# A change to a kernel

A Trainium2 kernel in Tile. Each change is traced through the code before it is run; then its result is given, and at the end why.

## The inputs

The reference program's inputs, by name, type and shape:

~~~text
x: float32 [625, 512]
src: int32 [20625]
dst: int32 [20625]
edge_type_4: int32 [20625]
edge_weight: float32 [20625]
L0_gnn_W_self: float32 [512, 512]
L0_gnn_b_self: float32 [512]
L0_gnn_W_rel: float32 [4, 512, 512]
L0_gnn_b_rel: float32 [4, 512]
L0_gnn_ln1_g: float32 [512]
L0_gnn_ln1_b: float32 [512]
L0_gnn_ln2_g: float32 [512]
L0_gnn_ln2_b: float32 [512]
L0_gnn_W_ffn1: float32 [512, 1024]
L0_gnn_b_ffn1: float32 [1024]
L0_gnn_W_ffn2: float32 [1024, 512]
L0_gnn_b_ffn2: float32 [512]
~~~

## The kernel

This version passes the check below. Parts that the changes do not touch are left out, as marked.

~~~python
from contextlib import ExitStack
import math
import concourse.bass as bass
import concourse.tile as tile
from concourse import mybir
from concourse.masks import make_identity
from concourse._compat import with_exitstack
F32 = mybir.dt.float32
F32R = mybir.dt.float32r
I32 = mybir.dt.int32
BF16 = mybir.dt.bfloat16
AF = mybir.ActivationFunctionType
ALU = mybir.AluOpType
P = 128
class EdgePlan:
    def __init__(self, n_nodes, n_tiles, n_free, nb):
        per_node = 1.0 + n_free / n_nodes
        def edge_of(node, sign):
            q = min(node, n_nodes) / n_nodes
            return node * per_node + sign * (4.0 * math.sqrt(n_free * q * (1.0 - q)) + 1.0)
        self.window = []
        for j in range(n_tiles):
            lo = max((n for n in range(n_nodes) if edge_of(n, 1) <= j * P), default=0)
            hi = min((n for n in range(n_nodes) if edge_of(n, -1) > j * P + P - 1), default=n_nodes)
            self.window.append((lo, hi))
        self.s1, self.s8 = round(P / per_node), round(8 * P / per_node)
        starts = [self.s8 * (j // 8) + self.s1 * (j % 8) for j in range(n_tiles)]
        self.base = min(w[0] - s for w, s in zip(self.window, starts))
# ... lines 29 to 34 stand in the diff
    N, D = out.shape
    R = w_rel.shape[0]
    F = w_ffn1.shape[1]
    NT = edges.shape[2]
    NB = -(-N // P)
    NP = NB * P
    KD = D // P
    KF = F // P
    EPS = 1e-5
    ep = EdgePlan(N, NT, n_edges - N, NB)
    plan = ep.blocks
    NC = R * NB
    HOTS = 4
    OUTER = (0, NB - 1)
    tiles_of = {b: [j for j in range(NT) if plan[j] == [b]] for b in OUTER}
    outer = [(b, tiles_of[b][0], len(tiles_of[b])) for b in OUTER]
    def window(b, j):
        return max(ep.window[j][0], b * P), min(ep.window[j][1], (b + 1) * P)
    PE, DVE, ACT = mybir.EngineType.PE, mybir.EngineType.DVE, mybir.EngineType.Activation
    const = ctx.enter_context(tc.tile_pool(name="const", bufs=1))
    work = ctx.enter_context(tc.tile_pool(name="work", bufs=2))
    dram = ctx.enter_context(tc.tile_pool(name="dram", bufs=1, space=bass.MemoryType.DRAM))
    ps = ctx.enter_context(tc.tile_pool(name="ps", bufs=4, space=bass.MemoryType.PSUM))
    ps_acc = ctx.enter_context(tc.tile_pool(name="ps_acc", bufs=3, space=bass.MemoryType.PSUM))
    ps_one = ctx.enter_context(tc.tile_pool(name="ps_one", bufs=1, space=bass.MemoryType.PSUM))
    early_stack = ctx.enter_context(ExitStack())
    early = early_stack.enter_context(tc.tile_pool(name="early", bufs=1))
    xs = const.tile([P, NB, D], F32, name="xs")
# ... lines 63 to 66 left out
    bf1 = const.tile([P, KF], F32, name="bf1")
    w1_sb = const.tile([P, KD, F], F32, name="w1_sb")
    w2_sb = const.tile([P, KF, D], F32, name="w2_sb")
# ... lines 70 to 75 left out
        for k0, k1 in ks:
# ... lines 77 to 80 left out
        nc.sync.dma_start(to, bass.AP(tensor=rows_in.tensor, offset=rows_in.offset + n0,
                                      ap=[[0, P], [1, n1 - n0]]))
# ... lines 83 to 94 left out
    def later_loads(r):
        if r == 0:
            load_wr(2)
            nc.sync.dma_start(ws_sb, w_self.rearrange("(k p) n -> p k n", p=P))
            nc.sync.dma_start(bf1, bf1_in)
# ... lines 100 to 102 left out
        if r == 2:
            nc.sync.dma_start(w2_sb, w_ffn2.rearrange("(k p) n -> p k n", p=P))
    bself_bc, g1_bc, b1_bc, g2_bc, b2_bc, bf2_bc = (
        rows[:, i * D:(i + 1) * D] for i in range(6))
    zeros = const.tile([P, D], BF16, name="zeros")
    nc.vector.memset(zeros, 0.0)
    ident = const.tile([P, P], F32, name="ident")
    make_identity(nc, ident)
    ones = const.tile([P, 1], F32, name="ones")
    nc.vector.memset(ones, 1.0)
    gelu_of = const.tile([P, 1], F32, name="gelu_of")
    half = const.tile([P, 1], F32, name="half")
    nc.vector.memset(half, -0.5)
    rs_col = const.tile([P, 1], F32, name="rs_col")
    nc.vector.memset(rs_col, -8192.0)
    node_row = const.tile([P, NP], F32, name="node_row")
# ... lines 119 to 125 stand in the diff
        mv = work.tile([P, 2], F32, tag="mv", name=f"mv_{name}", bufs=HOTS)
        nc.vector.bn_aggr(mv, st)
        t = work.tile([P, 3], F32, tag="rs", name=f"rs_{name}", bufs=HOTS)
# ... lines 129 to 155 stand in the diff
        rstd = rsqrt_pow(t, False)
        nb_ = work.tile([P, 1], F32, tag="nb", name=f"nb_{i}", bufs=4)
        nc.vector.tensor_scalar(nb_, mean, rstd, -1.0, op0=ALU.mult, op1=ALU.mult)
        for c in (slice(0, D // 2), slice(D // 2, D)) if i == 0 else (slice(0, D),):
            nc.scalar.activation(z[:, i, c], xs[:, i, c], AF.Relu, bias=nb_, scale=rstd)
    table = dram.tile([R * NP, D], F32, name="table")
    KEPT = 5
    kept = {}
    def table_rows(r, i, between=None):
        p = ps.tile([P, D], F32, tag="ps", name=f"pt_{r}_{i}")
        for k in range(KD):
            if k == KD // 2 and between:
                between()
            nc.tensor.matmul(p, hT[:, k, i * P:(i + 1) * P], wr_sb[r][:, k, :],
                             start=(k == 0), stop=(k == KD - 1))
        c = r * NB + i
        if c >= NC - KEPT:
            m = kept[c] = const.tile([P, D], F32, name=f"m_{c}")
        else:
            m = early.tile([P, D], F32, tag="msg", name=f"m_{c}", bufs=3)
        nc.vector.tensor_add(m, p, brel_bc[:, r * D:(r + 1) * D])
        row0 = r * NP + i * P
        nc.sync.dma_start(table[row0:row0 + P, :], m)
    def self_part(i):
        p = []
        def half_of(k0):
            if k0 == 0:
                p.append(ps.tile([P, D], F32, tag="ps", name=f"pz_{i}"))
# ... lines 184 to 193 stand in the diff
    wgt = ed[:, 3, :].bitcast(F32)
    row_i = const.tile([P, NT], I32, name="row_i")
    n_out = const.tile([1, 1], I32, name="n_out")
    lim = early.tile([P, 4, NT], F32, name="lim")
    limits = []
    for j in range(NT):
        b0, b1 = plan[j][0], plan[j][-1]
        limits.append(window(b0, j) if b0 == b1 and b0 in OUTER else (b0 * P, (b1 + 1) * P))
    def set_limits(a):
        j0 = 0
        for j in range(1, NT + 1):
            if j == NT or limits[j][a] != limits[j0][a]:
                nc.gpsimd.memset(lim[:, a, j0:j], float(limits[j0][a]))
                j0 = j
    def edge_columns():
        nc.vector.scalar_tensor_tensor(row_i, typ_f, float(NP), src_f, op0=ALU.mult, op1=ALU.add)
    def count_outside():
        nc.vector.tensor_tensor(lim[:, 0, :], dst_f, lim[:, 0, :], op=ALU.is_lt)
        nc.vector.tensor_tensor(lim[:, 1, :], dst_f, lim[:, 1, :], op=ALU.is_ge)
        nc.vector.tensor_scalar(lim[:, 3, :], lim[:, 2, :], float(ep.width), None, op0=ALU.is_ge)
        nc.vector.tensor_scalar(lim[:, 2, :], lim[:, 2, :], 0.0, None, op0=ALU.is_lt)
        cnt = const.tile([P, 1], F32, name="cnt")
        nc.vector.reduce_sum(cnt, lim.rearrange("p a t -> p (a t)"), axis=mybir.AxisListType.X)
        def total():
            pcnt = ps.tile([P, D], F32, tag="ps", name="pcnt")
            nc.tensor.matmul(pcnt[0:1, 0:1], cnt, ones, start=True, stop=True)
            nc.vector.tensor_copy(n_out, pcnt[0:1, 0:1])
        return total
    NE = sum(n for _, _, n in outer)
    GW = D // NC
    outer_tiles = [(b, j) for b, j0, n in outer for j in range(j0, j0 + n)]
    bank_of = []
    for b, j in outer_tiles:
        lo, hi = window(b, j)
# ... lines 228 to 232 left out
    key = early.tile([P, 3, NE], F32, name="key")
    sums_w = {}
# ... lines 235 to 238 left out
    def outer_columns():
# ... lines 240 to 242 left out
        for b, j0, n in outer:
            to, at = slice(k, k + n), slice(j0, j0 + n)
# ... lines 245 to 253 left out
        for _, j0, n in outer:
            to, at = slice(k, k + n), slice(j0, j0 + n)
# ... lines 256 to 261 left out
    def empty_bank(k):
        b, n0, n1 = bank_of[k]
        p, t = bank[-1], early.tile([P, D], F32, tag="sum", name=f"sum_{b}_{n0}", bufs=3)
        if b not in sums_w:
            sums_w[b] = const.tile([P, NC, P], F32, name=f"sums_w{b}")
# ... lines 267 to 279 left out
        end = bank_of[k + 1][1] if k + 1 < NE and bank_of[k + 1][0] == b else n1
# ... lines 281 to 285 left out
    def outer_hots(k0, n):
        oh = early.tile([P, 2, P], F32, tag="os", name=f"os_{k0}", bufs=2)
# ... lines 288 to 291 left out
        for k in range(k0, k0 + n):
            b, j = outer_tiles[k]
            lo, hi = window(b, j)
            if first_of_bank(k):
                hi = bank_of[k][2]
            for part in range(2):
                nc.scalar.activation(ohw[:, k - k0, part, :], oh[:, k - k0, :], AF.Copy,
                                     scale=w2[:, part, k:k + 1].bitcast(F32))
            ow = early.tile([P, GW * NC], F32R, tag="od", name=f"od_{k}", bufs=OD)
# ... lines 301 to 304 left out
    def outer_sums(k0, n, ohw, ows):
        for k, ow in zip(range(k0, k0 + n), ows):
            _, n0, n1 = bank_of[k]
            lo, hi = window(*outer_tiles[k])
            last = k + 1 == NE or first_of_bank(k + 1)
            if first_of_bank(k):
                bank.append(ps_acc.tile([P, D], F32, tag="acc", name=f"bank_{k}"))
            for part in range(2):
                start = part == 0 and first_of_bank(k)
                end = n1 if start else hi
# ... lines 315 to 318 left out
    rdeg = const.tile([P, NB], F32, name="rdeg")
    W = ep.width
# ... lines 321 to 323 left out
    dst_mod = const.tile([P, NT], F32, name="dst_mod")
# ... lines 325 to 340 left out
    def degree_hots(j0, nj, rel, row_w, w3):
        oc = work.tile([P, nj, W], BF16, tag="oc", name=f"oc_{j0}", bufs=HOTS)
        nc.vector.tensor_tensor(oc, rel[:, j0:j0 + nj].unsqueeze(2).to_broadcast([P, nj, W]),
                                row_w.unsqueeze(1).to_broadcast([P, nj, W]), op=ALU.is_equal)
        return j0, nj, oc, w3
    pdeg = {}
    def degree_sums(j0, nj, oc, w3):
        for j in range(j0, j0 + nj):
            s = ep.starts[j]
            lo, hi = max(s, 0), min(s + W, NP)
            for q in range(lo // D, (hi - 1) // D + 1):
                a, z_ = max(lo, q * D), min(hi, (q + 1) * D)
                if q not in pdeg:
                    pool, tag = (ps_one, "one") if q == 0 else (ps, "ps")
                    pdeg[q] = pool.tile([P, D], F32, tag=tag, name=f"pdeg_{q}")
                    nc.tensor.matmul(pdeg[q][:3, :], zeros[:, :3], zeros, start=True, stop=False)
                last = j == NT - 1 or ep.starts[j + 1] >= (q + 1) * D
                nc.tensor.matmul(pdeg[q][:3, a - q * D:z_ - q * D], w3[:, j, :], oc[:, j - j0, a - s:z_ - s],
                                 start=False, stop=last)
    dg = const.tile([3, NP], F32, name="dg")
    def degree_end():
        for q, p in pdeg.items():
            n = min(D, NP - q * D)
            nc.vector.tensor_copy(dg[:, q * D:q * D + n], p[:3, :n])
        def spread_rows():
            pr = ps.tile([P, D], F32, tag="ps", name="pr")
            for b in range(NB):
                nc.tensor.matmul(pr[:, b:b + 1], dg[:, b * P:(b + 1) * P], ones[:3, :], start=True, stop=True)
# ... lines 369 to 445 stand in the diff
        nc.sync.dma_start(out[b * P:b * P + whole, c], o[:whole, c])
# ... lines 447 to 457 stand in the diff
    for _, _, n in outer:
        groups += [(k + a, min(2, n - a)) for a in range(0, n, 2)]
        k += n
    with tc.manual_schedule(engines={PE, DVE, ACT, mybir.EngineType.Pool}):
        stats = variance(xs[:, 0, :], "x0")
        def next_norm(i):
            nonlocal stats
            if i < NB:
                pre_norm(i, *stats)
            if i + 1 < NB:
                stats = variance(xs[:, i + 1, :], f"x{i + 1}")
        warm = ps_one.tile([P, D], F32, tag="one", name="warm")
        for _ in range(WARM):
            nc.tensor.matmul(warm, zeros[:, :P], zeros, start=True, stop=True)
        next_norm(0)
        hots, hots_1, made = [], [], 0
# ... lines 474 to 477 left out
        for r in range(R):
            for i in range(NB):
# ... lines 480 to 482 left out
                table_rows(r, i, next_transposed if r == 0 and i + 1 < NB else None)
# ... lines 484 to 487 left out
                for _ in range(2):
                    if (r, i) >= (0, 2) and groups:
                        hots_1.append(outer_hots(*groups.pop(0)))
                if (r, i) == (0, NB - 1):
                    set_limits(1)
                if (r, i) == (1, 0):
                    nc.scalar.activation(gelu_of, ones, AF.Gelu)
                if (r, i) == (2, 0):
                    edge_columns()
                    cols = degree_columns()
                if r == 3:
                    nc.vector.tensor_add(z[:, i, :], z[:, i, :], bself_bc)
                    nc.vector.tensor_add(xs[:, i, :], xs[:, i, :], b2_bc)
                if (r, i) == (3, 0):
                    for g_bc in (g1_bc, g2_bc):
                        nc.vector.tensor_scalar(g_bc, g_bc, 1.0 / RS, None, op0=ALU.mult)
                if hots and (r, i) > (2, 2):
                    degree_sums(*hots.pop(0))
                if r >= 2 and i > 0 and made < len(chunks):
                    hots.append(degree_hots(*chunks[made], *cols))
                    made += 1
                if (r, i) == (2, NB - 1):
                    total_outside = count_outside()
            later_loads(r)
        for made_ in hots_1:
            outer_sums(*made_)
        for made_ in hots:
            degree_sums(*made_)
# ... lines 516 to 664 stand in the diff
        nc.vector.memset(z, 0.0)
        with tc.For_i(0, NT, 1) as j:
            gi = const.tile([P, 1], I32, name="gi")
            nc.vector.tensor_copy(gi, row_i[:, bass.ds(j, 1)])
# ... lines 669 to 675 stand in the diff
            go = const.tile([P, NP], F32, tag="T", name="go")
            nc.vector.tensor_scalar(go, node_row, gw[:, 0:1], gw[:, 1:2],
                                    op0=ALU.is_equal, op1=ALU.mult)
            pd = ps.tile([P, D], F32, tag="ps", name="pd")
            for b in range(NB):
                pg = ps_one.tile([P, D], F32, tag="one", name=f"pg{b}")
                nc.tensor.matmul(pg[:NG], go[:, b * NG:(b + 1) * NG], gm, start=True, stop=True)
                nc.vector.tensor_add(z[:NG, b, :], z[:NG, b, :], pg[:NG])
                nc.tensor.matmul(pd[:NG, b:b + 1], go[:, b * NG:(b + 1) * NG], ones, start=True, stop=True)
            nc.vector.tensor_add(dg[:NG], dg[:NG], pd[:NG, :NB])
        nc.vector.tensor_scalar(dg, dg, 1.0, None, op0=ALU.max)
        nc.vector.reciprocal(dg, dg)
        with tc.For_i(0, NB, 1) as b:
            zb = edge.tile([P, D], F32, tag="ms", name="zb", bufs=MS)
            nc.sync.dma_start(zb, z_kept[bass.ds(b * NG, P), :])
            xb = edge.tile([P, D], F32, tag="ms", name="xb", bufs=MS)
            nc.sync.dma_start(xb, x[bass.ds(b * NG, P), :])
            nc.vector.tensor_add(xb, xb, b2_bc)
            rd = work.tile([P, 1], F32, tag="rd", name="rd")
            nc.vector.tensor_copy(rd, dg[:, bass.ds(b, 1)])
# ... lines 696 to 710 stand in the diff
_OUTS = [((625, 512), "float32")]
def kernel(**inputs):
    import numpy as _np
    import concourse.bacc as _bacc
    from concourse.bass_utils import run_bass_kernel_spmd as _run
    nc = _bacc.Bacc("TRN2", target_bir_lowering=False, num_devices=1)
    a = {k: _np.ascontiguousarray(v) for k, v in inputs.items()}
    n_nodes = a["x"].shape[0]
    n_edges = a["src"].shape[0]
    nt = -(-n_edges // P)
    def tiled(v, fill):
        v = _np.concatenate([v, _np.full(nt * P - n_edges, fill, v.dtype)])
        return v.reshape(nt, P).T
    edges = _np.ascontiguousarray(_np.stack([
        tiled(a["src"], 0), tiled(a["dst"], n_nodes - 1), tiled(a["edge_type_4"], 0),
        tiled(a["edge_weight"], 0).view(_np.int32)], axis=1))
    x = _np.concatenate([a["x"], _np.zeros((-n_nodes % P, a["x"].shape[1]), a["x"].dtype)])
    rows = _np.concatenate([a[k].reshape(-1) for k in _ROWS])[None]
    bf1 = _np.ascontiguousarray(a["L0_gnn_b_ffn1"].reshape(-1, P).T)
    arrays, args = {}, []
    for name, v in [("x", x), ("edges", edges), *((k, a[k]) for k in _WS), ("rows", rows), ("bf1", bf1)]:
        arrays[f"in_{name}_dram"] = v
        args.append(nc.dram_tensor(f"in_{name}_dram", v.shape, mybir.dt.from_np(v.dtype), kind="ExternalInput").ap())
    for i, (shape, dtype) in enumerate(_OUTS):
        dt = mybir.dt.from_np(_np.dtype(dtype))
        args.append(nc.dram_tensor(f"out_{i}_dram", shape, dt, kind="ExternalOutput").ap())
# ... lines 737 to 740 left out
~~~

## The check

Each version is built for the chip and then run in the instruction-level simulator with its race detector on. The run must end, and the outputs must be finite and agree with the reference within bounds. A version can fail by a data race, a semaphore race, a deadlock, NaN or inf, wrong values, a read of memory that it has not written, or a refusal by the build. The simulator fills memory that was never written with NaN and refuses most reads of bytes that still belong to an earlier tile. Tile gives a tile its slot at its first write; tiles of one tag take their slots in the order in which the code first writes them, while other ready work may be reordered; a deadlock over slots is found when the kernel is built.

## Change 1, to the kernel above

~~~diff
--- before.py
+++ after.py
@@ -29,6 +29,62 @@
         self.width = max(w[1] - s for w, s in zip(self.window, starts)) - self.base
         self.starts = [s + self.base for s in starts]
         self.blocks = [[b for b in range(nb) if lo < (b + 1) * P and hi > b * P] for lo, hi in self.window]
+class Plan:
+    class Op:
+        pass
+    def __init__(self, buffers):
+        self.buffers, self.ops = dict(buffers), []
+    def op(self, engine, us, fn, after=(), take=(), give=(), lag=0.08, rank=None, order=False):
+        o = Plan.Op()
+        o.engine, o.us, o.fn, o.take, o.give, o.lag, o.rank = engine, us, fn, list(take), list(give), lag, rank
+        if engine == "PE":
+            o.lag = max(lag, 0.25)
+        o.after = [(a, a.us if order and a.engine == engine else a.us + (0.0 if a.engine == engine == "PE" else a.lag))
+                   for a in after if a is not None]
+        o.n, o.at, o.nexts = len(self.ops), None, []
+        for a, _ in o.after:
+            a.nexts.append(o)
+        self.ops.append(o)
+        return o
+    def emit(self):
+        for o in reversed(self.ops):
+            o.tail = o.us + o.lag + max((b.tail for b in o.nexts), default=0.0)
+        order = self.times()
+        for o in order:
+            if o.fn:
+                o.fn()
+    def times(self):
+        left, order, t = list(self.ops), [], 0.0
+        free, buffers, back = {"POOL": 3.8}, dict(self.buffers), []
+        key = lambda o: (o.rank if o.rank else (4, -o.tail), o.n)
+        while left:
+            for e in [e for e in back if e[0] <= t + 1e-6]:
+                back.remove(e)
+                buffers[e[1]] += 1
+            can = {}
+            for o in left:
+                if free.get(o.engine, 0.0) > t + 1e-6 or any(buffers[k] < o.take.count(k) for k in o.take):
+                    continue
+                if any(a.at is None or a.at + d > t + 1e-6 for a, d in o.after):
+                    continue
+                if o.engine not in can or key(o) < key(can[o.engine]):
+                    can[o.engine] = o
+            for o in can.values():
+                if any(buffers[k] < o.take.count(k) for k in o.take):
+                    continue
+                o.at = t
+                for k in o.take:
+                    buffers[k] -= 1
+                back += [(t + o.us + o.lag, k) for k in o.give]
+                free[o.engine] = t + o.us
+                left.remove(o)
+                order.append(o)
+            if not can:
+                times = [e[0] for e in back] + list(free.values())
+                times += [max(a.at + d for a, d in o.after) for o in left
+                          if o.after and all(a.at is not None for a, _ in o.after)]
+                t = min(x for x in times if x > t + 1e-6)
+        return order
 @with_exitstack
 def gnn_layer(ctx, tc, x, edges, w_self, w_rel, w_ffn1, w_ffn2, rows_in, bf1_in, out, n_edges):
     nc = tc.nc
@@ -119,7 +175,7 @@
     nc.gpsimd.iota(node_row, pattern=[[1, NP]], base=0, channel_multiplier=0,
                    allow_small_or_imprecise_dtypes=True)
     def variance(in_, name):
-        st = work.tile([P, 6], F32, tag="bn", name=f"st_{name}")
+        st = work.tile([P, 6], F32, tag="bn", name=f"st_{name}", bufs=HOTS)
         nc.vector.bn_stats(st, in_)
         return aggregate(st, name)
     def aggregate(st, name):
@@ -129,27 +185,20 @@
         nc.vector.tensor_scalar(t[:, 0:1], mv[:, 1:2], EPS, None, op0=ALU.add)
         return mv[:, 0:1], t
     RS = -8192.0
-    def rsqrt_scaled(t):
-        v, y, a = (t[:, j:j + 1] for j in range(3))
-        nc.vector.tensor_scalar(y.bitcast(I32), v.bitcast(I32), 1, None, op0=ALU.logical_shift_right)
-        nc.vector.tensor_scalar(y.bitcast(I32), y.bitcast(I32), -1.0, float(0x5F3759DF),
-                                op0=ALU.mult, op1=ALU.add)
-        for three in (3.0, 12.0, 768.0):
-            nc.vector.scalar_tensor_tensor(a, y, v, y, op0=ALU.mult, op1=ALU.mult)
-            nc.vector.scalar_tensor_tensor(y, a, three, y, op0=ALU.subtract, op1=ALU.mult)
-        return y
     def rsqrt_pow(t, scale):
         v, y = t[:, 0:1], t[:, 1:2]
         nc.gpsimd.tensor_tensor(y, v, half, op=ALU.pow)
         if scale:
             nc.gpsimd.tensor_tensor(y, y, rs_col, op=ALU.mult)
         return y
-    def transposed(dest, in_, i, name):
-        n = dest.shape[1]
+    def turn(in_, name, n=KD):
         p = ps.tile([P, KD, P], F32, tag="ps", name=f"tp_{name}")
         for k in range(n):
             nc.tensor.transpose(p[:, k, :], in_[:, k * P:(k + 1) * P], ident)
-        nc.scalar.copy(dest[:, :, i * P:(i + 1) * P], p[:, :n, :])
+        return p
+    def transposed(dest, in_, i, name):
+        n = dest.shape[1]
+        nc.scalar.copy(dest[:, :, i * P:(i + 1) * P], turn(in_, name, n)[:, :n, :])
     z = const.tile([P, NB, D], F32, name="z")
     hT = const.tile([P, KD, NP], F32, tag="T", name="hT")
     def pre_norm(i, mean, t):
@@ -184,10 +233,10 @@
             for k in range(k0, k0 + KD // 2):
                 nc.tensor.matmul(p[0], hT[:, k, i * P:(i + 1) * P], ws_sb[:, k, :],
                                  start=(k == 0), stop=(k == KD - 1))
-            if k0 > 0:
-                nc.vector.tensor_add(z[:, i, :], p[0], z[:, i, :])
-                nc.sync.dma_start(z_kept[i * P:(i + 1) * P, :], z[:, i, :])
-        return [lambda k0=k0: half_of(k0) for k0 in range(0, KD, KD // 2)]
+        def done():
+            nc.vector.tensor_add(z[:, i, :], p[0], z[:, i, :])
+            nc.sync.dma_start(z_kept[i * P:(i + 1) * P, :], z[:, i, :])
+        return (lambda: half_of(0)), (lambda: half_of(KD // 2)), done
     z_kept = dram.tile([NP, D], F32, name="z_kept")
     fl = const.tile([P, 3, NT], F32, name="fl")
     src_f, dst_f, typ_f = fl[:, 0, :], fl[:, 1, :], fl[:, 2, :]
@@ -369,77 +418,101 @@
             nc.vector.tensor_scalar(rdeg, pr[:, :NB], 1.0, None, op0=ALU.max)
             nc.vector.reciprocal(rdeg, rdeg)
         return spread_rows
-    def outer_products():
-        order = list(range(NC - KEPT, NC)) + list(range(NC - KEPT))
-        def load(i):
-            if i < NC:
-                kept[order[i]] = edge.tile([P, D], F32, tag="tr", name=f"tr_{i}", bufs=LA)
-                nc.sync.dma_start(kept[order[i]], table[order[i] * P:(order[i] + 1) * P, :])
-        def step(i):
-            if i == 0:
-                for i_ in range(LA):
-                    load(KEPT + i_)
-            for b in OUTER:
-                if i == 0:
-                    pool, tag = (ps_acc, "acc") if b == 0 else (ps_one, "one")
-                    acc[b,] = pool.tile([P, D], F32, tag=tag, name=f"acc{b}")
-                nc.tensor.matmul(acc[b,], sums_w[b][:, order[i], :], kept[order[i]],
-                                 start=(i == 0), stop=(i == NC - 1))
-            if i >= KEPT:
-                load(i + LA)
-        return [(1.72, 0.0, lambda i=i: step(i)) for i in range(NC)]
-    def first_norm(zi, name, pool_pow=False):
-        mean, t = variance(zi, f"z{name}")
-        a = work.tile([P, D], F32, tag="ow", name=f"za_{name}", bufs=HOTS)
-        nc.vector.scalar_tensor_tensor(a, zi, mean, g1_bc, op0=ALU.subtract, op1=ALU.mult)
-        rstd = rsqrt_pow(t, True) if pool_pow else rsqrt_scaled(t)
-        x1 = work.tile([P, D], F32, tag="ow", name=f"x1_{name}", bufs=HOTS)
-        nc.vector.scalar_tensor_tensor(x1, a, rstd, b1_bc, op0=ALU.mult, op1=ALU.add)
-        nc.vector.tensor_add(zi, x1, bf2_bc)
-        return x1
-    def feed_forward(x1T_b, gT, members, name, halves=False):
+    def rsqrt_steps(box, first):
+        def col(j):
+            return box["t"][:, j:j + 1]
+        def guess():
+            v, y = col(0), col(1)
+            nc.vector.tensor_scalar(y.bitcast(I32), v.bitcast(I32), 1, None, op0=ALU.logical_shift_right)
+            nc.vector.tensor_scalar(y.bitcast(I32), y.bitcast(I32), -1.0, float(0x5F3759DF),
+                                    op0=ALU.mult, op1=ALU.add)
+        def improve(three):
+            v, y, a = col(0), col(1), col(2)
+            nc.vector.scalar_tensor_tensor(a, y, v, y, op0=ALU.mult, op1=ALU.mult)
+            nc.vector.scalar_tensor_tensor(y, a, three, y, op0=ALU.subtract, op1=ALU.mult)
+        return [("r0", "DVE", 0.36, guess, [first])] + [
+            (f"r{i + 1}", "DVE", 0.40, lambda three=three: improve(three), [f"r{i}"])
+            for i, three in enumerate((3.0, 12.0, 768.0))]
+    def first_norm(zi, name, got, pool_pow=False):
+        def stats_():
+            got["st"] = work.tile([P, 6], F32, tag="bn", name=f"st_z{name}", bufs=HOTS)
+            nc.vector.bn_stats(got["st"], zi)
+        def mean_():
+            got["mean"], got["t"] = aggregate(got["st"], f"z{name}")
+        def centred():
+            got["a"] = edge.tile([P, D], F32, tag="ow", name=f"za_{name}", bufs=OW)
+            nc.vector.scalar_tensor_tensor(got["a"], zi, got["mean"], g1_bc, op0=ALU.subtract, op1=ALU.mult)
+        def scaled():
+            got["x1"] = edge.tile([P, D], F32, tag="ow", name=f"x1_{name}", bufs=OW)
+            nc.vector.scalar_tensor_tensor(got["x1"], got["a"], got["t"][:, 1:2], b1_bc, op0=ALU.mult, op1=ALU.add)
+        def bias():
+            nc.vector.tensor_add(zi, got["x1"], bf2_bc)
+        rs = [("r3", "POOL", 1.2, lambda: rsqrt_pow(got["t"], True), ["mean"])] if pool_pow else \
+            rsqrt_steps(got, "mean")
+        return [("st", "DVE", 0.68, stats_, []), ("mean", "DVE", 0.36, mean_, ["st"])] + rs + [
+            ("a", "DVE", 0.70, centred, ["mean"]), ("x1", "DVE", 0.72, scaled, ["a", "r3"]),
+            ("bias", "DVE", 0.66, bias, ["x1"])]
+    def feed_forward(x1T_b, box, members, name, halves=False):
         H = 5 * D // 8
         nn = members[-1][0].stop
+        pus = {}
         def up(f):
-            pu = ps.tile([P, D], F32, tag="ps", name=f"pu_{name}_{f}")
+            pu = pus[f] = ps.tile([P, D], F32, tag="ps", name=f"pu_{name}_{f}")
             for k in range(KD):
                 nc.tensor.matmul(pu[:, :nn], w1_sb[:, k, f * P:(f + 1) * P], x1T_b[:, k, :nn],
                                  start=(k == 0), stop=(k == KD - 1))
-            nc.scalar.activation(gT[:, f, :nn], pu[:, :nn], AF.Gelu, bias=bf1[:, f:f + 1])
+        def act(f):
+            nc.scalar.activation(box["gT"][:, f, :nn], pus[f][:, :nn], AF.Gelu, bias=bf1[:, f:f + 1])
         def down(i):
             at, zi, xi, store = members[i]
             n = at.stop - at.start
             cols = [slice(0, H), slice(H, D)] if halves else [slice(0, D)]
-            st = []
+            po, got = {}, {}
             def part(h, f0, f1):
                 c = cols[h]
                 w = c.stop - c.start
                 if f0 == 0:
-                    st.append(ps.tile([P, D], F32, tag="ps", name=f"po_{name}_{i}_{h}"))
-                po = st[-1]
+                    po[h] = ps.tile([P, D], F32, tag="ps", name=f"po_{name}_{i}_{h}")
                 for f in range(f0, f1):
-                    nc.tensor.matmul(po[:n, :w], gT[:, f, at], w2_sb[:, f, c], start=(f == 0), stop=(f == KF - 1))
-                if f1 < KF:
-                    return
+                    nc.tensor.matmul(po[h][:n, :w], box["gT"][:, f, at], w2_sb[:, f, c],
+                                     start=(f == 0), stop=(f == KF - 1))
+            def summed(h):
+                c = cols[h]
                 if h == 0:
-                    st[:] = [work.tile([P, D], F32, tag="ow", name=f"y_{name}_{i}", bufs=HOTS),
-                             work.tile([P, 2, 6], F32, tag="bn", name=f"st_y{name}_{i}"), po]
+                    got["y"] = edge.tile([P, D], F32, tag="ow", name=f"y_{name}_{i}", bufs=OW)
+                    got["st"] = work.tile([P, 2, 6], F32, tag="bn", name=f"st_y{name}_{i}", bufs=HOTS)
                     if n < P:
-                        nc.vector.tensor_copy(st[0], zi)
-                y, bn = st[:2]
-                nc.vector.tensor_add(y[:n, c], po[:n, :w], zi[:n, c])
-                nc.vector.bn_stats(bn[:, h, :], y[:, c])
-                if h == len(cols) - 1:
-                    mean, t = aggregate(bn[:, :len(cols), :], f"y{name}_{i}")
-                    a = work.tile([P, D], F32, tag="ow", name=f"ya_{name}_{i}", bufs=HOTS)
-                    nc.vector.scalar_tensor_tensor(a, y, mean, g2_bc, op0=ALU.subtract, op1=ALU.mult)
-                    rstd = rsqrt_scaled(t)
-                    for c in cols:
-                        nc.vector.scalar_tensor_tensor(y[:, c], a[:, c], rstd, xi[:, c], op0=ALU.mult, op1=ALU.add)
-                        store(y, c)
+                        nc.vector.tensor_copy(got["y"], zi)
+                nc.vector.tensor_add(got["y"][:n, c], po[h][:n, :c.stop - c.start], zi[:n, c])
+            def stats_(h):
+                nc.vector.bn_stats(got["st"][:, h, :], got["y"][:, cols[h]])
+            def mean_():
+                got["mean"], got["t"] = aggregate(got["st"][:, :len(cols), :], f"y{name}_{i}")
+            def centred():
+                got["a"] = edge.tile([P, D], F32, tag="ow", name=f"ya_{name}_{i}", bufs=OW)
+                nc.vector.scalar_tensor_tensor(got["a"], got["y"], got["mean"], g2_bc,
+                                               op0=ALU.subtract, op1=ALU.mult)
+            def scaled():
+                for c in cols:
+                    nc.vector.scalar_tensor_tensor(got["y"][:, c], got["a"][:, c], got["t"][:, 1:2], xi[:, c],
+                                                   op0=ALU.mult, op1=ALU.add)
+                    store(got["y"], c)
             n_f = 2 * len(cols)
-            return [lambda h=h, f=f: part(h, f, f + n_f) for h in range(len(cols)) for f in range(0, KF, n_f)]
-        return [lambda f=f: up(f) for f in range(KF)], [d for i in range(len(members)) for d in down(i)]
+            parts = [(h, f, f + n_f, n_f * 0.87 * (cols[h].stop - cols[h].start) / D, lambda h=h, f=f: part(h, f, f + n_f))
+                     for h in range(len(cols)) for f in range(0, KF, n_f)]
+            norm = []
+            for h in range(len(cols)):
+                w = (cols[h].stop - cols[h].start) / D
+                norm.append((f"y{h}", "DVE", 0.66 * w + (0.5 if n < P else 0.0), lambda h=h: summed(h),
+                             [f"po{h}", "z"] + ([f"y{h - 1}"] if h else [])))
+                norm.append((f"st{h}", "DVE", 0.70 * w, lambda h=h: stats_(h), [f"y{h}"]))
+            norm.append(("mean", "DVE", 0.36, mean_, [f"st{h}" for h in range(len(cols))]))
+            norm += rsqrt_steps(got, "mean")
+            norm.append(("a", "DVE", 0.70, centred, ["mean"]))
+            norm.append(("scaled", "DVE", 0.72, scaled, ["a", "r3"]))
+            norm.append(("stored", "SP", 0.0, None, ["scaled"]))
+            return parts, norm
+        return [(lambda f=f: up(f), lambda f=f: act(f)) for f in range(KF)], [down(i) for i in range(len(members))]
     def store_block(b, o, c):
         n = min(P, N - b * P)
         whole = n if n == P else n // 16 * 16
@@ -447,11 +520,15 @@
         if whole < n:
             nc.scalar.dma_start(out[b * P + whole:N, c], o[whole:n, c])
     DG = 27
-    MS = 6
+    MS = 7
     OD = 7
     OH = 4
     WARM = 13
-    HL = 5
+    HL = 6
+    LO = 5
+    OHS = 4
+    OW = 6
+    GATHER = 1.33
     LA = 3
     chunks = [(j0, min(DG, NT - j0)) for j0 in range(0, NT, DG)]
     groups, k = [], 0
@@ -516,149 +593,159 @@
         spread_rows = degree_end()
     early_stack.close()
     edge = ctx.enter_context(tc.tile_pool(name="edge", bufs=3))
-    with tc.manual_schedule(engines={PE}):
-        x1T = const.tile([P, KD, NP], F32, tag="T", name="x1T")
-        gT = edge.tile([P, KF, 2 * P], F32, tag="gT", name="gT", bufs=1)
-        of_sum = {}
-        for j in range(NT):
-            if len(plan[j]) > 1 or plan[j][0] not in OUTER:
-                of_sum.setdefault(tuple(plan[j]), []).append(j)
-        order_of = sorted(of_sum, key=lambda bs: (not set(bs) & set(OUTER), -bs[0] if set(bs) & set(OUTER) else bs))
-        gathered = [j for bs in order_of for j in of_sum[bs]]
-        pending = {b: {(b,)} | {bs for bs in of_sum if b in bs} for b in range(NB)}
-        inner = [b for b in range(NB) if b not in OUTER]
-        together = [OUTER] + [[b] for b in inner]
-        place = {b: i for i, b in enumerate(b for bs in together for b in bs)}
-        acc, ohs = {}, {}
-        G = 4
-        def edge_tile(j):
-            ms = edge.tile([P, D], F32, tag="ms", name=f"ms_{j}", bufs=MS)
-            nc.gpsimd.indirect_dma_start(
-                out=ms, out_offset=None, in_=table[:, :],
-                in_offset=bass.IndirectOffsetOnAxis(ap=row_i[:, j:j + 1], axis=0))
-            w = wgt[:, j:j + 1]
-            hi = edge.tile([P, D], F32R, tag="hi", name=f"hi_{j}", bufs=HL)
-            nc.scalar.activation(hi, ms, AF.Copy, scale=w)
-            lo = edge.tile([P, D], F32R, tag="lo", name=f"lo_{j}", bufs=HL - 1)
-            nc.vector.scalar_tensor_tensor(lo, ms, w, hi.bitcast(F32), op0=ALU.mult, op1=ALU.subtract)
-            complete = []
-            bs = tuple(plan[j])
-            tiles = of_sum[bs]
-            at = j - tiles[0]
-            first, end = at == 0, j == tiles[-1]
-            if first:
-                acc[bs] = ps_acc.tile([P, D], F32, tag="acc", name=f"acc{bs[0]}_{len(bs)}")
-            if at % G == 0:
-                ng = min(G, tiles[-1] - j + 1)
-                ohs[bs] = edge.tile([P, G, P], F32R, tag="oh", name=f"oh_{j}", bufs=4)
-                d, row = (dst_f, node_row[:, bs[0] * P:(bs[0] + 1) * P]) if len(bs) == 1 else (dst_mod, node_row[:, :P])
-                nc.vector.tensor_tensor(
-                    ohs[bs][:, :ng, :], d[:, j:j + ng].unsqueeze(2).to_broadcast([P, ng, P]),
-                    row.unsqueeze(1).to_broadcast([P, ng, P]), op=ALU.is_equal)
-            oh = ohs[bs][:, at % G, :]
-            nc.tensor.matmul(acc[bs], oh, hi, start=first, stop=False)
-            nc.tensor.matmul(acc[bs], oh, lo, start=False, stop=end)
-            if end:
-                complete.append(bs)
-            return complete
-        FIRST, PACE, NORM = 10.0, 1.33, 5.0
-        now = 0.0
-        ready = FIRST
-        steps = []
-        number = [0]
-        def offer(rank, earliest, work_):
-            if work_:
-                number[0] += 1
-                steps.append((rank, number[0], earliest, work_))
-        def run(item):
-            nonlocal now
-            rank, _, _, work_ = item
-            steps.remove(item)
-            us, wait, step = work_[0]
-            step()
-            now += us
-            offer(rank, now + wait, work_[1:])
-        def add_sums(bs):
-            assert selves >= set(bs) and "spread" in ends
-            if len(bs) == 2:
-                H = P // 2
-                for b, rows_ in ((bs[0], slice(H, P)), (bs[1], slice(0, H))):
-                    nc.vector.scalar_tensor_tensor(z[rows_, b, :], acc[bs][rows_, :], rdeg[rows_, b:b + 1],
-                                                   z[rows_, b, :], op0=ALU.mult, op1=ALU.add)
-            else:
-                b = bs[0]
-                nc.vector.scalar_tensor_tensor(z[:, b, :], acc[bs], rdeg[:, b:b + 1], z[:, b, :],
-                                               op0=ALU.mult, op1=ALU.add)
-            for b in bs:
-                pending[b].remove(bs)
-                if not pending[b]:
-                    norm_and_feed(b)
-        def norm_and_feed(b):
-            nonlocal ready
-            last = b == inner[-1]
-            assert b in selves
-            x1 = first_norm(z[:, b, :], b, pool_pow=last)
-            ready = max(ready, now + NORM)
-            def turned():
-                transposed(x1T, x1, place[b], f"x1_{b}")
-                blocks = next(bs for bs in together if b in bs)
-                normed.add(b)
-                if set(blocks) <= normed:
-                    feed(blocks, last)
-            normed_at[0] = max(normed_at[0], now) + 5.5
-            offer(9, normed_at[0] + 3.5, [(0.7, 0.0, turned)])
-        to_feed = []
-        normed_at = [0.0]
-        normed = set()
-        def feed(blocks, last):
-            members, n = [], 0
-            for b in blocks:
-                nb_ = min(P, N - b * P)
-                members.append((slice(n, n + nb_), z[:, b, :], xs[:, b, :], lambda o, c, b=b: store_block(b, o, c)))
-                n += nb_
-            at = place[blocks[0]] * P
-            ups, downs = feed_forward(x1T[:, :, at:at + len(blocks) * P], gT, members, blocks[0], halves=last)
-            work_ = [(0.9 * len(blocks), 1.0 if st is ups[-1] else 0.0, st) for st in ups]
-            work_ += [(1.72, 0.0, st) for st in downs]
-            work_.append((0.0, 0.0, feed_next))
-            to_feed.append(work_)
-            if len(to_feed) == 1:
-                offer(10, now + 1.9, work_)
-        def feed_next():
-            to_feed.pop(0)
-            if to_feed:
-                offer(10, now, to_feed[0])
-        selves = set()
-        def self_steps(i):
-            first, second = self_part(i)
-            return [(1.72, 0.0, first), (1.72, 0.0, lambda: (second(), selves.add(i)))]
-        selfs = {i: self_steps(i) for i in range(NB)}
-        ends = {}
-        products = outer_products()
-        def read_outside():
-            ends["outside"] = nc.values_load(n_out[0:1, 0:1], min_val=0, max_val=2 * P * NT)
-        chain = products[:3] + selfs[inner[1]] + [(0.2, 0.0, total_outside)] + products[3:7]
-        chain += [(0.1, 0.0, read_outside)] + products[7:]
+    x1T = const.tile([P, KD, NP], F32, tag="T", name="x1T")
+    of_sum = {}
+    for j in range(NT):
+        if len(plan[j]) > 1 or plan[j][0] not in OUTER:
+            of_sum.setdefault(tuple(plan[j]), []).append(j)
+    order_of = sorted(of_sum, key=lambda bs: (not set(bs) & set(OUTER), -bs[0] if set(bs) & set(OUTER) else bs))
+    inner = [b for b in range(NB) if b not in OUTER]
+    together = [OUTER] + [[b] for b in inner]
+    place = {b: i for i, b in enumerate(b for bs in together for b in bs)}
+    G = 4
+    todo = Plan(dict(ms=MS, hi=HL, lo=LO, oh=OHS, tr=LA, ps=4, acc=3, one=1, ow=2 * OW, gT=1))
+    op = todo.op
+    at_ = {}
+    turned_down = op("PE", 0.3, lambda: at_.update(spread=spread_rows()), rank=(2, 0.5), take=["ps"])
+    spread = op("DVE", 0.5, None, after=[turned_down], give=["ps"], rank=(0.6,))
+    def read_outside():
+        at_["outside"] = nc.values_load(n_out[0:1, 0:1], min_val=0, max_val=2 * P * NT)
+    own = {}
+    for n, b in enumerate((OUTER[1], inner[-1], inner[0], OUTER[0], inner[1])):
+        first, second, done = self_part(b)
+        rank = (2, n if n < 4 else 4.5)
+        s = op("PE", 1.74, first, take=["ps"], rank=rank)
+        s = op("PE", 1.74, second, after=[s], lag=0.25, rank=rank)
+        own[b] = op("DVE", 0.68, done, after=[s], give=["ps"], rank=(0.6,))
+    acc = {}
+    adds = {b: [] for b in range(NB)}
+    def gather(j, ms):
+        ms[j] = edge.tile([P, D], F32, tag="ms", name=f"ms_{j}", bufs=MS)
+        nc.gpsimd.indirect_dma_start(
+            out=ms[j], out_offset=None, in_=table[:, :],
+            in_offset=bass.IndirectOffsetOnAxis(ap=row_i[:, j:j + 1], axis=0))
+    def high(j, ms, hi):
+        hi[j] = edge.tile([P, D], F32R, tag="hi", name=f"hi_{j}", bufs=HL)
+        nc.scalar.activation(hi[j], ms[j], AF.Copy, scale=wgt[:, j:j + 1])
+    def low(j, ms, hi, lo):
+        lo[j] = edge.tile([P, D], F32R, tag="lo", name=f"lo_{j}", bufs=LO)
+        nc.vector.scalar_tensor_tensor(lo[j], ms[j], wgt[:, j:j + 1], hi[j].bitcast(F32),
+                                       op0=ALU.mult, op1=ALU.subtract)
+    def edge_hots(bs, j, ng, ohs):
+        ohs[0] = edge.tile([P, G, P], F32R, tag="oh", name=f"oh_{j}", bufs=OHS)
+        d, row = (dst_f, node_row[:, bs[0] * P:(bs[0] + 1) * P]) if len(bs) == 1 else (dst_mod, node_row[:, :P])
+        nc.vector.tensor_tensor(
+            ohs[0][:, :ng, :], d[:, j:j + ng].unsqueeze(2).to_broadcast([P, ng, P]),
+            row.unsqueeze(1).to_broadcast([P, ng, P]), op=ALU.is_equal)
+    def edge_sum(bs, j, k, ohs, hi, lo):
+        tiles = of_sum[bs]
+        if j == tiles[0]:
+            acc[bs] = ps_acc.tile([P, D], F32, tag="acc", name=f"acc{bs[0]}_{len(bs)}")
+        nc.tensor.matmul(acc[bs], ohs[0][:, k, :], hi[j], start=(j == tiles[0]), stop=False)
+        nc.tensor.matmul(acc[bs], ohs[0][:, k, :], lo[j], start=False, stop=(j == tiles[-1]))
+    def add_to(b, of, rows_):
+        nc.vector.scalar_tensor_tensor(z[rows_, b, :], of()[rows_, :], rdeg[rows_, b:b + 1], z[rows_, b, :],
+                                       op0=ALU.mult, op1=ALU.add)
+    H = P // 2
+    ms, hi, lo = {}, {}, {}
+    g_last, n = None, 0
+    for bs in order_of:
+        tiles = of_sum[bs]
+        m = None
+        for k, j in enumerate(tiles):
+            rank = (0, n)
+            if k % G == 0:
+                ng, ohs = min(G, len(tiles) - k), [None]
+                hots_op = op("DVE", 0.17 * ng + 0.03, lambda bs=bs, j=j, ng=ng, ohs=ohs: edge_hots(bs, j, ng, ohs),
+                             take=["oh"], rank=(0.5, n))
+            g_last = op("POOL", GATHER, lambda j=j: gather(j, ms), after=[g_last], take=["ms"], lag=2.4, order=True,
+                        rank=rank)
+            h = op("ACT", 0.69, lambda j=j: high(j, ms, hi), after=[g_last], take=["hi"], rank=rank)
+            l = op("DVE", 0.70, lambda j=j: low(j, ms, hi, lo), after=[h], take=["lo"], give=["ms"], rank=rank)
+            end = j == tiles[-1]
+            m = op("PE", 0.47, lambda bs=bs, j=j, k=k, ohs=ohs: edge_sum(bs, j, k % G, ohs, hi, lo),
+                   after=[h, l, hots_op, m], take=["acc"] if k == 0 else [],
+                   give=["hi", "lo"] + (["oh"] if end or k % G == G - 1 else []), lag=0.25, rank=rank)
+            n += 1
+        for q, b in enumerate(bs):
+            half_ = slice(0, P) if len(bs) == 1 else slice(H, P) if q == 0 else slice(0, H)
+            m = op("DVE", 0.72, lambda b=b, bs=bs, half_=half_: add_to(b, lambda: acc[bs], half_),
+                   after=[m, spread, own[b]], give=["acc"] if b == bs[-1] else [], rank=(1, n))
+            adds[b].append(m)
+    chunk_at = list(range(NC - KEPT, NC)) + list(range(NC - KEPT))
+    def chunk_load(i):
+        kept[chunk_at[i]] = edge.tile([P, D], F32, tag="tr", name=f"tr_{i}", bufs=LA)
+        nc.sync.dma_start(kept[chunk_at[i]], table[chunk_at[i] * P:(chunk_at[i] + 1) * P, :])
+    def chunk_sum(i):
         for b in OUTER:
-            chain.append((0.0, 0.0, lambda b=b: add_sums((b,))))
-        first = selfs[OUTER[1]] + selfs[inner[-1]]
-        chain = first[:2] + [(0.2, 0.0, lambda: ends.update(spread=spread_rows()))] + first[2:] + \
-            selfs[inner[0]] + selfs[OUTER[0]] + chain
-        offer(1, 0.0, chain)
-        left = list(gathered)
-        while left or steps:
-            if left and ready <= now:
-                for bs in edge_tile(left.pop(0)):
-                    add_sums(bs)
-                now += 0.5
-                ready += PACE
-                continue
-            can = [it for it in steps if it[2] <= now]
-            if can:
-                run(min(can))
-            else:
-                now = min([it[2] for it in steps] + ([ready] if left else []))
-    with tc.If(ends["outside"] > 0):
+            if i == 0:
+                pool, tag = (ps_acc, "acc") if b == OUTER[0] else (ps_one, "one")
+                acc[b,] = pool.tile([P, D], F32, tag=tag, name=f"acc{b}")
+            nc.tensor.matmul(acc[b,], sums_w[b][:, chunk_at[i], :], kept[chunk_at[i]],
+                             start=(i == 0), stop=(i == NC - 1))
+    m = ld = None
+    for i in range(NC):
+        if i >= KEPT:
+            ld = op("SP", 0.3, lambda i=i: chunk_load(i), after=[ld], take=["tr"], lag=3.0, order=True, rank=(0, i))
+        m = op("PE", 1.74, lambda i=i: chunk_sum(i), after=[m, ld], take=["acc", "one"] if i == 0 else [],
+               give=["tr"] if i >= KEPT else [], lag=0.25, rank=(2, 4 + 0.01 * i if i < 3 else 5 + 0.01 * i))
+        if i == 6:
+            c = op("PE", 0.1, lambda: total_outside(), after=[m], take=["ps"], give=["ps"], lag=2.0, rank=(2, 5.065))
+        if i == 10:
+            op("PE", 0.1, read_outside, after=[c, m], rank=(2, 5.105))
+    for b in OUTER:
+        adds[b].append(op("DVE", 0.72, lambda b=b: add_to(b, lambda: acc[b,], slice(0, P)),
+                          after=[m, spread, own[b]], give=["acc" if b == OUTER[0] else "one"], rank=(1, n)))
+    turned = {}
+    sums_done = {}
+    for b in range(NB):
+        got, dep = {}, adds[b]
+        steps = first_norm(z[:, b, :], b, got, pool_pow=(b == inner[-1]))
+        made = {}
+        for name, eng, us, fn, needs in steps:
+            made[name] = op(eng, us, fn, after=[made[a] for a in needs] if needs else dep,
+                            take=["ow"] * (2 if name in ("a", "x1") else 0),
+                            give=["ow"] * {"x1": 2, "bias": 1}.get(name, 0), rank=None)
+        p = [None]
+        t = op("PE", 0.46, lambda got=got, p=p, b=b: p.__setitem__(0, turn(got["x1"], f"x1_{b}")),
+               after=[made["x1"]], take=["ps"], give=["ow"], rank=(3,))
+        turned[b] = op("ACT", 0.62, lambda p=p, b=b: nc.scalar.copy(x1T[:, :, place[b] * P:(place[b] + 1) * P], p[0]),
+                       after=[t], give=["ps"], rank=None)
+        sums_done[b] = made["bias"]
+    d_last = None
+    for blocks in together:
+        members, n = [], 0
+        last = blocks == together[-1]
+        for b in blocks:
+            nb_ = min(P, N - b * P)
+            members.append((slice(n, n + nb_), z[:, b, :], xs[:, b, :], lambda o, c, b=b: store_block(b, o, c)))
+            n += nb_
+        at = place[blocks[0]] * P
+        box = {}
+        def new_gT(box=box, name=blocks[0]):
+            box["gT"] = edge.tile([P, KF, 2 * P], F32, tag="gT", name=f"gT_{name}", bufs=1)
+        ups, downs = feed_forward(x1T[:, :, at:at + len(blocks) * P], box, members, blocks[0], halves=last)
+        gel = []
+        for f, (up, act) in enumerate(ups):
+            d_last = op("PE", 1.66 if len(blocks) > 1 else 0.91,
+                        (lambda up=up, new_gT=new_gT: (new_gT(), up())) if f == 0 else up,
+                        after=[turned[b] for b in blocks] + [d_last], take=["ps"] + (["gT"] if f == 0 else []),
+                        rank=None)
+            gel.append(op("ACT", 0.46 if len(blocks) > 1 else 0.37, act, after=[d_last], give=["ps"], rank=None))
+        for i, (parts, norm) in enumerate(downs):
+            made, d = {}, None
+            for h, f0, f1, us, fn in parts:
+                d = op("PE", us, fn, after=gel[f0:f1] + [d], take=["ps"] if f0 == 0 else [],
+                       give=["gT"] if i == len(downs) - 1 and f1 == KF and h == parts[-1][0] else [], rank=None)
+                made[f"po{h}"] = d
+            made["z"] = sums_done[blocks[i]]
+            for name, eng, us, fn, needs in norm:
+                made[name] = op(eng, us, fn, after=[made[a] for a in needs],
+                                take=["ow"] * (2 if name in ("y0", "a") else 0),
+                                give=["ps"] if name[0] == "y" else ["ow"] * 4 if name == "stored" else [], rank=None)
+    with tc.manual_schedule(engines={PE, DVE, ACT, mybir.EngineType.Pool, mybir.EngineType.SP}):
+        todo.emit()
+    with tc.If(at_["outside"] > 0):
         NG = N // NB
         dg = const.tile([P, NB], F32, name="dg_all")
         nc.vector.memset(dg, 0.0)
@@ -669,7 +756,7 @@
             gw = const.tile([P, 2], F32, name="gw")
             nc.vector.tensor_copy(gw[:, 0:1], dst_f[:, bass.ds(j, 1)])
             nc.vector.tensor_copy(gw[:, 1:2], wgt[:, bass.ds(j, 1)])
-            gm = work.tile([P, D], F32, tag="ow", name="gm", bufs=HOTS)
+            gm = edge.tile([P, D], F32, tag="ow", name="gm", bufs=OW)
             nc.gpsimd.indirect_dma_start(
                 out=gm, out_offset=None, in_=table[:, :],
                 in_offset=bass.IndirectOffsetOnAxis(ap=gi[:, 0:1], axis=0))
@@ -696,15 +783,24 @@
             ext = edge.tile([P, D], F32, tag="ms", name="ext", bufs=MS)
             nc.vector.tensor_copy(ext, z[:, bass.ds(b, 1), :].rearrange("p b d -> p (b d)"))
             nc.vector.scalar_tensor_tensor(zb, ext, rd, zb, op0=ALU.mult, op1=ALU.add)
-            x1 = first_norm(zb, "again")
+            got = {}
+            for _, _, _, step, _ in first_norm(zb, "again", got):
+                step()
             x1T = const.tile([P, KD, NP], F32, tag="T", name="x1T_again")
-            transposed(x1T, x1, 0, "x1_again")
-            gT = edge.tile([P, KF, 2 * P], F32, tag="gT", name="gT_again", bufs=1)
+            transposed(x1T, got["x1"], 0, "x1_again")
+            box = {"gT": edge.tile([P, KF, 2 * P], F32, tag="gT", name="gT_again", bufs=1)}
             ups, downs = feed_forward(
-                x1T[:, :, :P], gT,
+                x1T[:, :, :P], box,
                 [(slice(0, P), zb, xb, lambda o, c: nc.sync.dma_start(out[bass.ds(b * NG, NG), :], o[:NG]))], "again")
-            for step in ups + downs:
-                step()
+            for up, act in ups:
+                up()
+                act()
+            for parts, norm in downs:
+                for *_, step in parts:
+                    step()
+                for _, _, _, step, _ in norm:
+                    if step:
+                        step()
 _WS = ["L0_gnn_W_self", "L0_gnn_W_rel", "L0_gnn_W_ffn1", "L0_gnn_W_ffn2"]
 _ROWS = ["L0_gnn_b_rel", "L0_gnn_b_self", "L0_gnn_ln1_g", "L0_gnn_ln1_b", "L0_gnn_ln2_g",
          "L0_gnn_ln2_b", "L0_gnn_b_ffn2"]
~~~

### Trace

1. The diff, hunk by hunk.
 - `Plan` is new: a build-time list scheduler with buffer counts and per-engine times, whose `emit` calls closures in planned order.
 - `variance`: tag `bn` goes from the pool default 2 to `HOTS` = 4.
 - `rsqrt_scaled` is removed; `transposed` is split into `turn` (PE, tag `ps`) plus the ACT copy.
 - `self_part` returns two PE halves and `done` (DVE add, sync store).
 - `outer_products` is removed; `first_norm` and `feed_forward` become lists of steps; tag `ow` moves from `work` to `edge`, `OW` = 6.
 - Constants: MS 7, HL 6, LO 5, OHS 4, LA still 3.
 - The main phase becomes ops, emitted under `manual_schedule` over PE, DVE, ACT, Pool and SP.
 - The `If` block calls the step lists in order.

2. Does emission order alone make a cycle among engines? `emit` makes one total order, and each closure runs after those in its `after`. An op is placed only when `a.at is None or a.at + d > t + 1e-6` is false for every predecessor. Every data wait therefore points backward in the list, and per-engine queues that follow the list cannot cycle on data. Only slot waits remain.

3. Slots of the edge stream, first trips. `gather(0)` takes `ms`; `high` takes `hi` after it; `low` takes `lo` and gives `ms`. Both readers of `ms_0` are emitted by then, because `low` has `after=[h]`. `edge_sum` gives `hi` and `lo` after its two matmuls. Gather 7 is the eighth, so it needs a credit, which returns only at `t + o.us + o.lag` of `low(0)`. That is after emission of all readers. MS, HL, LO and OHS match the `bufs` of the tiles. Group k%G==3, or the last tile of a group of tiles, gives `oh`. `hots_op` has rank (0.5, n), so groups of hots are written in order. No forward slot wait here.

4. PSUM. Pools are 4 + 3 + 1 = 8 banks, as `Plan(... ps=4, acc=3, one=1 ...)`. `up` takes `ps`, `act` gives it. `part` at f0 == 0 takes one, and `y0`/`y1` each give one (`name[0] == "y"`). `turn` takes one, and the ACT copy gives it. `spread_rows` emits both its PE and DVE work in one closure, and the empty DVE op gives the bank later. The accumulator is taken at k == 0 and given by the add with `b == bs[-1]`; for a pair, the second add is chained after the first through `m`. `chunk_sum(0)` takes one `acc` and one `one` for OUTER 0 and OUTER 1 and both are given by the last adds. Keys `(0,)` and `(4,)` do not meet `of_sum`, which omits single outer blocks. Two groups never share a bank, so a `start` clears no foreign bits, the bank-wide clear that the Trainium skill (PSUM) describes.

5. Tag `T`: `hT` and `x1T` share one slot in `const`. Could the first copy into `x1T` be emitted before a self product still reading `hT`? The five self parts have ranks (2, 0) to (2, 4.5) on PE and no predecessors apart from their own halves; they need only a `ps` buffer. `turn` has rank (3,) and needs a `ps` buffer as well, so whenever it could be chosen, a pending first half would be ready and win. A second half follows with `a.us + 0.0` and also wins. The ACT copy comes after the turn, so every `hT` read is emitted earlier. The question is answered by the ranks.

6. Tag `ow`: 12 credits for 6 tiles, two per tile. `a` takes 2, `x1` takes 2 and gives 2 for `a`; `bias` and `turn` give one each. Could two half-released `x1` tiles make a false slot? It takes two x1 tiles between bias and turn while eight further credits are out, that is four more tiles' worth held. Five blocks, each with at most two live tiles per norm, and a turn that outranks all feed-forward work, make that remote. A false credit would also only delay a DVE op until a PE transpose whose inputs are already computed. In the second norm, `y0` and `a` take 4 and `stored` gives 4 after the store is emitted.

7. Uncounted tags: `bn`, `mv`, `rs` have four slots and are not in `Plan`. A fifth live chain, begun before the first one's `x1` or `scaled` on DVE, would block that queue. Chains live from `mean` to `x1`, about 3.3 us of DVE work. OUTER blocks end with the chunk sums, inner blocks one after another with the gathers, and the downs of OUTER supply two more. Five at once would need a coincidence that the priorities by tail tend to dissolve. It stays a small risk.

8. Tag `gT`: the first `up` of a group takes it through `new_gT()`, and the last part of the last member gives it. `act` reads `box["gT"]` when run, after `new_gT`. The default arguments bind the right `box`. `d_last` chains the ups only, and the credit keeps the next tile after all down matmuls.

9. Late-bound names. `lambda j=j: gather(j, ms)` uses function-level `ms, hi, lo`, not rebound before `emit`. `acc[bs]` inside `add_to` is captured through `bs=bs`; `half_` is distinct from the tile `half`; `b`, `p`, `got` are defaults. In `first_norm`, `name` and `zi` are arguments. `got["t"][:, 1:2]` is column 1, which is `y` both in `rsqrt_steps` and in `rsqrt_pow`; the scaling by -8192 agrees, with g already multiplied by 1/RS.

10. Data orders in z. `own[b]` precedes each add; `dep = adds[b]` puts all adds before `bn_stats`; `bias` follows `x1`, so `centred` has read z; `y0` needs `z`, which is `bias`. Chunk loads: `kept[chunk_at[i]]` for i < 5 are the kept tiles; i = 5 to 19 follow loads, three `tr` buffers, each given by the matmuls that read it. `n_out` is written by `total_outside` before `read_outside`, `after=[c, m]`. `outside` is set before the `If`.

11. Legality: `tensor_tensor` pow on Pool takes SBUF columns only, respecting the rule in the Trainium skill (PSUM) that GpSimd cannot access PSUM. DVE instructions reading PSUM have one PSUM tensor input each; half-block rows start at 64 or 0, the same on both sides. No new operand form appears.

12. Space: `edge` grows by ms, hi, lo 2 KiB each and ow 12 KiB, while `work` loses 8 KiB. `edge` follows `early_stack.close()`, so part of the growth may lie in bytes of the early pool. Several tiles are left out; the total cannot be formed.

13. Fallback: step lists run in dependency order st, mean, r0 to r3, a, x1, bias; then up/act pairs, parts, norm with `if step`. At most four ps tiles rotate, each read before reuse. `gm` uses `ow` with the same `bufs`.

14. Weighing: the riskiest new access is the first write of `x1T` over `hT`, closed by ranks (2, ·) before (3,). What is left is the uncounted small tags and half credits of `ow` (deadlock at build) and the unseen space total. The forecast is a pass.

Verdict before the run: it passes the check (chance of passing: 77 in 100).

### Result

The version deadlocked.

~~~text
DeadlockException: Deadlock detected!
Tile gT_1_2707 (needed by I-2719, InstActivation from kernel.py::465) is waiting for a slot of tag 'gT' of pool 'edge' (bufs=1); all of that tag's slots are held by gT_0_2315.
Tile pu_1_3_2729 (needed by I-2730, InstMatmult from kernel.py::462) is waiting for a slot of tag 'ps' of pool 'ps' (bufs=4); all of that tag's slots are held by po_0_0_0_2598, pu_1_0_2708, pu_1_1_2713, pu_1_2_2721.
If the tiles on a line above must be live at the same time, raise bufs= for their tag or give some of them another tag.
  line 833, in kernel: with tile.TileContext(nc) as tc:
~~~

## Trying a fix

The gelu I-2719 cannot first write gT_1 while gT_0 is held; I-2730 wants a `ps` bank for pu_1_3, but pu_1_0 to pu_1_2 await gelus and po_0_0_0 is unfinished. `made, d = {}, None` starts an independent down chain per member, yet only the last member gives `gT`. With N = 625, block 4 has 113 rows, so its `y0` costs 0.5 more, its tail is longer and it goes first. Its credit then admits group 1's ups before block 0's remaining parts, which read gT_0. Those parts sit behind pu_1_3 on PE: a cycle. The repair can make the giver last; chaining `d` across members does so without another op. The halves of `ow` also come back before both readers of one `x1` are placed; one op after both should return them.

~~~diff
--- before.py
+++ after.py
@@ -706,8 +706,9 @@
             made[name] = op(eng, us, fn, after=[made[a] for a in needs] if needs else dep,
                             take=["ow"] * (2 if name in ("a", "x1") else 0),
-                            give=["ow"] * {"x1": 2, "bias": 1}.get(name, 0), rank=None)
+                            give=["ow"] * {"x1": 2}.get(name, 0), rank=None)
         p = [None]
         t = op("PE", 0.46, lambda got=got, p=p, b=b: p.__setitem__(0, turn(got["x1"], f"x1_{b}")),
-               after=[made["x1"]], take=["ps"], give=["ow"], rank=(3,))
+               after=[made["x1"]], take=["ps"], rank=(3,))
+        op("SP", 0.0, None, after=[made["bias"], t], give=["ow"] * 2, rank=None)
         turned[b] = op("ACT", 0.62, lambda p=p, b=b: nc.scalar.copy(x1T[:, :, place[b] * P:(place[b] + 1) * P], p[0]),
                        after=[t], give=["ps"], rank=None)
@@ -733,6 +734,7 @@
                         rank=None)
             gel.append(op("ACT", 0.46 if len(blocks) > 1 else 0.37, act, after=[d_last], give=["ps"], rank=None))
+        d = None
         for i, (parts, norm) in enumerate(downs):
-            made, d = {}, None
+            made = {}
             for h, f0, f1, us, fn in parts:
                 d = op("PE", us, fn, after=gel[f0:f1] + [d], take=["ps"] if f0 == 0 else [],
~~~

All of block 0's down matmuls now precede block 4's, whose last part returns `gT`, so every reader of gT_0 is emitted before an up of group 1. Both `ow` credits return only after `bias` and the turn. No tile grows. The plan's order shifts, so the uncounted `bn`, `mv` and `rs` slots could meet a fifth live chain, and data checks have not run yet. These risks look moderate. Chance of passing: 83 in 100.

The patched version passed the check.

The pass confirms that the `gT` cycle is gone; the patched version was not run on a chip. The patch cures the fault for the check but orders more than needed: chaining `d` gives up any interleaving of the two `OUTER` down chains. An empty op after both last parts, giving `gT`, would also put the credit after every reader; that form was not run. The `ow` hunk was never tested alone, so neither its need nor its effect is proven. The queue order behind `pu_1_3` is inferred from the code.

## Why change 1 failed

Deciding rule: the plan's credit must not return before the slot's last reader is emitted. A part's place in the list of members is no dependency. Something that the planner enforces, such as dependencies or ranks, must put the return of the credit after every chain that reads the tile. A credit that returns too early need not deadlock, but it does when a reader is queued behind work that waits for the slot. The rule comes from how Tile grants a slot: with all of the tag's slots held, the first write of the next tile waits for all readers of one that holds a slot, and under `manual_schedule` an engine's queue keeps its order.

Before the change, the main phase's `gT` was one tile, made once. `feed` put all ups, then all downs, then `feed_next` into one list, so the next group was offered only after both members' downs.

On a chip. The build stops while the instructions are being ordered, so no program exists and nothing reaches a chip.

The trace in hindsight. Step 8 went wrong: "the credit keeps the next tile after all down matmuls". It took the condition `i == len(downs) - 1` for an order, while `after=gel[f0:f1] + [d]` holds no part of the other member and `rank=None` orders by tail and readiness.

Step 2 reduced the risk rightly to slot waits.

Step 4's "Two groups never share a bank" does not hold for `pr`: `spread_rows` writes `NB` one-column groups into that one bank. Each of them is a single matmul with `start=True, stop=True`, so no partial sum is lost, and this had no part in the deadlock.

Step 6's claim that a false credit "would also only delay a DVE op" is unproved: a slot whose reader is queued later can block a queue, as `gT` did here. The patched version changes the `ow` credits too, so its pass does not tell whether the old ones would have deadlocked. It leaves the small tags of step 7 uncounted, and they did not deadlock in that schedule.

To carry over. Where a build-time planner counts buffer credits, check that a tile's credit is returned only after every chain that reads it, and that dependencies or ranks which the planner enforces, not mere list position, put the giving op there. The giving op may be the last reader or an empty op after all readers.
